# A change to a kernel

A Trainium2 kernel in raw Bass. Each change is traced through the code before it is run; then its result is given, and at the end why.

## The inputs

From the reference program:

~~~python
kernel_name = 'mk_prb_d1_jaxref_r8_b86ce2'
_drawn_inputs = setup_inputs
def setup_inputs(seed: int=0):
    np.random.seed(seed)
    _w = jnp.asarray
    def _L0_attn_setup():
        import jax, jax.numpy as jnp
        import numpy as np
        LN_EPS = 1e-05
        DENOM_EPS = 1e-06
        NUM_HEADS = 16
        def _layer_norm(x, gamma, beta):
            mu = jnp.mean(x, axis=-1, keepdims=True)
            var = jnp.mean(jnp.square(x - mu), axis=-1, keepdims=True)
            return (x - mu) * jax.lax.rsqrt(var + LN_EPS) * gamma + beta
        key = jax.random.key(seed)
        k1, k2, k3 = jax.random.split(key, 3)
        B, L, D = (4, 512, 128)
        x = jax.random.normal(k1, (B, L, D), dtype=jnp.float32)
        gamma = jnp.ones((D,), dtype=jnp.float32)
        beta = jnp.zeros((D,), dtype=jnp.float32)
        Wqkv = jax.random.normal(k2, (D, 3 * D), dtype=jnp.float32) / np.sqrt(D)
        Wout = jax.random.normal(k3, (D, D), dtype=jnp.float32) / np.sqrt(D)
        return {'x': x, 'gamma': gamma, 'beta': beta, 'Wqkv': Wqkv, 'Wout': Wout}
    _L0_attn_in = _L0_attn_setup()
    def _L0_ffn_setup():
        import jax, jax.numpy as jnp
        import numpy as np
        B, C, D = (2, 256, 128)
        I = 256
        E, K = (8, 2)
        CF = 1.25
        key = jax.random.key(seed)
        k1, k2, k3, k4 = jax.random.split(key, 4)
        scale = 0.02
        return {'hidden_states': jax.random.normal(k1, (B, C, D), jnp.float32), 'Wg': jax.random.normal(k2, (E, D), jnp.float32) * scale, 'W1': jax.random.normal(k3, (E, D, 2 * I), jnp.float32) * scale, 'W2': jax.random.normal(k4, (E, I, D), jnp.float32) * scale}
    _L0_ffn_in = _L0_ffn_setup()
    _d = {'L0_attn_x': _L0_attn_in['x'], 'L0_attn_gamma': _L0_attn_in['gamma'], 'L0_attn_beta': _L0_attn_in['beta'], 'L0_attn_Wqkv': _L0_attn_in['Wqkv'], 'L0_attn_Wout': _L0_attn_in['Wout'], 'L0_ffn_Wg': _L0_ffn_in['Wg'], 'L0_ffn_W1': _L0_ffn_in['W1'], 'L0_ffn_W2': _L0_ffn_in['W2']}
    _x0 = _d['L0_attn_x']
    _d['L0_attn_x'] = jax.random.normal(jax.random.fold_in(jax.random.key(seed), 1), (2, 1024, 128), dtype=_x0.dtype)
    del _x0
    return _d
def setup_inputs(seed=0):
    import zlib
    import numpy as np
    out = dict(_drawn_inputs(seed))
    spreads = {'L0_attn_gamma': (1.0, 0.6), 'L0_attn_beta': (0.0, 0.492)}
    factors = {'L0_ffn_Wg': 8.0, 'L0_ffn_W1': 8.0, 'L0_ffn_W2': 8.0}
    for name, (base, spread) in spreads.items():
        noise = np.random.default_rng([zlib.crc32(name.encode()), seed]).standard_normal(out[name].shape)
        drawn = base * np.exp(spread * noise) if base else spread * noise
        out[name] = jnp.asarray(drawn.astype(out[name].dtype))
    for name, factor in factors.items():
        out[name] = (out[name] * factor).astype(out[name].dtype)
    return out
~~~

## The kernel

This version passes the check below. Parts that the changes do not touch are left out, as marked.

~~~python
from contextlib import ExitStack
import concourse.bass as bass
from concourse import mybir
F32 = mybir.dt.float32
F32R = mybir.dt.float32r
F16 = mybir.dt.float16
BF16 = mybir.dt.bfloat16
I32 = mybir.dt.int32
ALU = mybir.AluOpType
ACT = mybir.ActivationFunctionType
AX = mybir.AxisListType
P = 128
LN_EPS = 1e-5
DENOM_EPS = 1e-6
HEADS = 16
TOP_K = 2
CAPACITY_FACTOR = 1.25
GROUP = 4
DENSE = 1
EARLY = 2
KV_LAG = 4
RESULTS_AT = 2
HALVES = 2
W1_IN_QKV = {4: 1}
LOW_IN_QKV = {6: 1}
W1_IN_STEP = {(0, 0): 2, (1, 0): 3, (3, 0): 4, (5, 0): 5, (7, 0): 6, (9, 0): 7}
LOW_IN_STEP = {(0, 1): 2, (2, 1): 3, (4, 1): 4, (6, 1): 5, (8, 1): 6, (10, 1): 7}
SUMS_IN_STEP = {(1, 1): ("first", 0), (2, 1): ("first", 1), (3, 1): ("first", 2), (4, 1): ("first", 3),
                (5, 1): ("early", 0), (7, 1): ("early", 1)}
DROPPED = 16384.0
PARTS = ((0, 3), (3, 2))
TOKEN, RANKS, GATES, ROW = 128, 129, 131, 136
def moe_attention_block(nc, x, gamma, beta, wqkv, wout, wg_t, w1, w2, out):
    B, L, D = x.shape
    N = B * L
    E, _, F2 = w1.shape
    F = F2 // 2
    T = N // P
    G = T // GROUP
    TB = L // P
    CAP = int(N * TOP_K * CAPACITY_FACTOR / E)
    ST = CAP // P
    R = E - DENSE
    RT = R * ST
    HD = D // HEADS
    FC = F // P
    QKV = 3 * D
    KVW = D + HEADS
    assert D == P and CAP % P == 0 and sum(n for _, n in PARTS) == ST and N <= 2048 and FC == 2
    TH = T // HALVES
    GH = G // HALVES
    assert TOKEN == D and DENSE == 1
    routed_steps = [(e, j0, nj) for e in range(DENSE, E) for j0, nj in PARTS]
    all_token_steps = [(e, g * GROUP, GROUP, None) for e in range(DENSE) for g in range(G)]
    steps = [(e, j0, nj, r) for r, (e, j0, nj) in enumerate(routed_steps)] + all_token_steps[EARLY:]
    S = len(steps)
    step_of_routed = [s for s in range(S) if steps[s][3] is not None]
    first_dense = len(routed_steps)
    U = T // 2
    pieces = []
    for u in range(U + 2):
        pieces += ([("numerators", u)] if u < U else []) \
            + ([("transposes", u - 1)] if 0 <= u - 1 < U else []) \
            + ([("projection", u - 2)] if u >= 2 else [])
    sum_tiles, sums_with = [], {}
    def note_sum(name, tiles):
        sum_tiles.append(tiles)
        sums_with[name] = len(sum_tiles)
    for kind, u in pieces:
        if kind == "projection":
            note_sum((kind, u), (2 * u, 2 * u + 1))
    for s in range(S):
        for c in range(FC):
            if (s, c) in SUMS_IN_STEP:
                kind, i = SUMS_IN_STEP[s, c]
                if kind == "first":
                    note_sum((kind, i), tuple(range(i * GROUP, (i + 1) * GROUP)))
                else:
                    for j in range(GROUP):
                        note_sum((kind, i), (all_token_steps[i][1] + j,))
        if s >= 1 and steps[s - 1][3] is None:
            for j in range(GROUP):
                note_sum(("step", s - 1), (steps[s - 1][1] + j,))
    for j in range(GROUP):
        note_sum(("step", S - 1), (steps[-1][1] + j,))
    for k in range(TOP_K):
        for g in range(G):
            note_sum(("choice", k, g), tuple(range(g * GROUP, (g + 1) * GROUP)))
    for g in range(G):
        note_sum(("last", g), tuple(range(g * GROUP, (g + 1) * GROUP)))
    def earlier_sum(index, tiles):
        return max([i + 1 for i in range(index) if set(sum_tiles[i]) & set(tiles)], default=0)
    x_tiles = x.rearrange("b (t p) d -> p (b t) d", p=P)
    out_tiles = out.rearrange("b (t p) d -> p (b t) d", p=P)
    x_slots = nc.dram_tensor("x_slots", [R * CAP + TOP_K * N, ROW], F32).ap()
    x_slots_tiles = x_slots[0:R * CAP, :].rearrange("(r j p) w -> p r j w", p=P, j=ST)
    y_rows = nc.dram_tensor("y_rows", [TOP_K * N + 2 * CAP, D], F32).ap()
    y_last = nc.dram_tensor("y_last", [TOP_K * N + 2 * CAP, D], F32).ap()
    y_rows_tiles = y_rows[0:TOP_K * N, :].rearrange("(t p) d -> p t d", p=P)
    y_last_tiles = y_last[0:N, :].rearrange("(t p) d -> p t d", p=P)
    with ExitStack() as ctx:
        def sb(name, shape, dt=F32):
            return ctx.enter_context(nc.sbuf_tensor(name, shape, dt))
        def sem(name):
            return ctx.enter_context(nc.semaphore(name))
        xs = sb("xs", [P, T, D])
        acc = xs
        xa = sb("xa", [P, T, ROW])
        xn = xa[:, :, 0:D]
        xT_hi = sb("xT_hi", [P, N], F32R)
        xT_lo = sb("xT_lo", [P, N], F32R)
        w1_raw = sb("w1_raw", [P, E, F2])
        w1_hi = sb("w1_hi", [P, E, F2], F32R)
        w1_lo = sb("w1_lo", [P, E, F2], F32R)
        w2_sb = sb("w2_sb", [P, E, FC, D])
        wqkv_sb = sb("wqkv_sb", [P, QKV])
        wqkv_hi = sb("wqkv_hi", [P, QKV], F32R)
# ... lines 118 to 159 left out
        gate_dense = sb("gate_dense", [P, T])
# ... lines 161 to 167 left out
        xg_lo = [sb(f"xg_lo{i}", [P, 3 * P], F32R) for i in range(2)]
        y_early = sb("y_early", [P, EARLY, GROUP * P])
        gelu = [sb(f"gelu{i}", [P, GROUP * P]) for i in range(2)]
        hid = [sb(f"hid{i}", [P, FC, GROUP * P]) for i in range(2)]
        pre = sb("pre", [P, T, 2 * D])
        wqkv_g, beta_cols = (pre[:, 0:2, :].rearrange("p t n -> p (t n)")[:, a:b] for a, b in ((0, QKV), (QKV, QKV + P)))
# ... lines 174 to 185 left out
        bank_x = [ctx.enter_context(nc.psum_tensor(f"bank_x{i}", [P, 512], F32)) for i in range(2)]
        bank_h = [ctx.enter_context(nc.psum_tensor(f"bank_h{i}", [P, 512], F32)) for i in range(4)]
        bank_y = ctx.enter_context(nc.psum_tensor("bank_y", [P, 512], F32))
        bank_a = ctx.enter_context(nc.psum_tensor("bank_a", [P, 512], F32))
# ... lines 190 to 271 left out
        def _(sp):
# ... lines 273 to 275 left out
            def load_w1(i):
                sp.dma_start(w1_raw[:, 2 * i:2 * i + 2, :],
                             w1[2 * i:2 * i + 2].rearrange("e p n -> p e n")).then_inc(w1_in[i], 16)
# ... lines 279 to 297 left out
            for i in range(2):
                sp.wait_ge(y_stored[i], 16 * ST * len(range(i, R - 1, 2)))
            for k in range(TOP_K):
                for g in range(G):
# ... lines 302 to 314 left out
        def _(pool):
            count = [0]
            def link(ins):
                count[0] += 1
                ins.then_inc(pool_step, 1)
                pool.wait_ge(pool_step, count[0])
# ... lines 321 to 356 left out
            for h in range(HALVES):
                pool.wait_ge(xn_act_ready, (h + 1) * GH)
                for k in range(TOP_K):
# ... lines 360 to 362 left out
                    for t in range(h * TH, (h + 1) * TH):
                        nc.gpsimd.indirect_dma_start(
                            x_slots, bass.IndirectOffsetOnAxis(ap=slot_i[:, k, t:t + 1], axis=0), xa[:, t, :], None,
                        ).then_inc(rows_out, 16)
            pool.wait_ge(zeros_stored, 16 * (TOP_K + 1))
            for r in range(R):
                if 2 <= r < R - 1:
                    pool.wait_ge(y_stored[r % 2], 16 * ST * (r // 2))
                pool.wait_ge(target_ready, r + 1)
                for i, (j0, nj) in enumerate(PARTS):
                    pool.wait_ge(y_evac, len(PARTS) * r + i + 1)
                    for n in range(r * ST + j0, r * ST + j0 + nj):
                        nc.gpsimd.indirect_dma_start(
                            y_rows if r < R - 1 else y_last,
                            bass.IndirectOffsetOnAxis(ap=target_i[:, n:n + 1], axis=0), rows[:, n, 0:D], None,
                        ).then_inc(y_stored[r % 2] if r < R - 1 else y_last_stored, 16)
        @block.scalar
        def _(act):
# ... lines 381 to 385 left out
            def root(g):
                act.wait_ge(mv_ready, g + 1)
                nc.scalar.activation(std1[:, g * GROUP:(g + 1) * GROUP], mv[:, g * GROUP:(g + 1) * GROUP, 1],
                                     ACT.Sqrt, bias=eps[:, 0:1]).then_inc(std1_ready, 1)
            def normalise(g):
                act.wait_ge(nmi_ready, g + 1)
                for t in range(g * GROUP + 2, (g + 1) * GROUP):
                    ins = nc.scalar.activation(xn[:, t, :], xs[:, t, :], ACT.Identity, scale=inv1[:, t:t + 1],
                                               bias=nmi[:, t:t + 1])
                ins.then_inc(xn_act_ready, 1)
            def transposed(g):
                act.wait_ge(xT_raw, g + 1)
                nc.scalar.activation(xT[:, g * 512:(g + 1) * 512], bank_x[g % 2][:, :],
                                     ACT.Copy).then_inc(xT_ready, 1)
            def upper_transposed(g):
                act.wait_ge(xT_ready, g + 1)
                nc.scalar.activation(xT_hi[:, g * 512:(g + 1) * 512], xT[:, g * 512:(g + 1) * 512],
                                     ACT.Copy).then_inc(xT_hi_ready, 1)
            def upper_w1(e):
                act.wait_ge(w1_in[e // 2], 16)
                nc.scalar.activation(w1_hi[:, e, :], w1_raw[:, e, :], ACT.Copy).then_inc(w1_hi_ready, 1)
            act.wait_ge(eps_ready, 1)
            nc.scalar.activation(unused[:, :], eps[:, :], ACT.Sqrt)
            def early_gelus(i, c):
                act.wait_ge(early_up, FC * i + c + 1)
                if i >= 1:
                    act.wait_ge(early_hid, FC * (i - 1) + c + 1)
                nc.scalar.activation(gelu[c][:, :], bank_h[2 * c][:, :], ACT.Gelu).then_inc(early_gelu, 1)
            def gap_power(h):
                act.wait_ge(gap_ready, h + 1)
                nc.scalar.activation(gap_exp[:, h * TH:(h + 1) * TH], gap[:, h * TH:(h + 1) * TH],
                                     ACT.Exp).then_inc(gap_exp_ready, 1)
# ... lines 418 to 447 left out
            def scaled_values(t):
                nc.scalar.activation(val[:, t, 0:D], bank_h[t % 4][:, 2 * D:QKV], ACT.Copy,
                                     scale=inv2[:, t:t + 1]).then_inc(val_ready, 1)
            def early_evacuate(i):
                act.wait_ge(early_down, i + 1)
                nc.scalar.activation(y_early[:, i, :], bank_x[i][:, :], ACT.Copy).then_inc(early_y, 1)
            def queries_transposed(g):
                act.wait_ge(qT_raw, g + 1)
                nc.scalar.activation(qT[:, g * 512:(g + 1) * 512], bank_x[g % 2][:, :],
                                     ACT.Copy).then_inc(qT_ready, 1)
            early_evacuate(0)
            for u in range(U):
                act.wait_ge(pre_ready, 2 * u + 2)
                nc.scalar.activation(expo[:, 2 * u:2 * u + 2, :], pre[:, 2 * u:2 * u + 2, :], ACT.Exp,
                                     bias=minus_one[:, 0:1]).then_inc(exp_ready, 1)
                scaled_values(2 * u)
                scaled_values(2 * u + 1)
                if u == 1:
                    early_evacuate(1)
                if u in W1_IN_QKV:
                    upper_w1(W1_IN_QKV[u])
                if u >= 3 and u % 2 == 1:
                    queries_transposed(u // 2 - 1)
            queries_transposed(G - 1)
            def attention_piece(kind, u):
                if kind == "transposes":
                    act.wait_ge(attT_raw, u + 1)
                    if u >= 2:
                        act.wait_ge(proj_raw, u - 1)
                    nc.scalar.activation(attT[u % 2][:, :], bank_x[1][:, 0:2 * P],
                                         ACT.Copy).then_inc(attT_ready, 1)
            def split_rows(s):
                r = steps[s][3]
                cols = steps[s][2] * P
                act.wait_ge(xg_raw, r + 1)
                if r >= 2:
                    act.wait_ge(up_done, FC * (step_of_routed[r - 2] + 1))
                nc.scalar.activation(xg_hi[r % 2][:, 0:cols], bank_x[0][:, 0:cols],
                                     ACT.Copy).then_inc(xg_hi_ready, 1)
            def evacuate(s):
                e, j0, nj, r = steps[s]
                if r is None:
                    return
                act.wait_ge(gate_ready, e - DENSE + 1)
                act.wait_ge(down_done, s + 1)
                for j in range(nj):
                    n = (e - DENSE) * ST + j0 + j
                    ins = nc.scalar.activation(rows[:, n, 0:D], bank_y[:, j * D:(j + 1) * D], ACT.Copy,
                                               scale=gate_slot[:, n:n + 1])
                ins.then_inc(y_evac, 1)
            for piece in pieces:
                attention_piece(*piece)
            nc.scalar.activation(unused[:, :], eps[:, :], ACT.Gelu)
            split_rows(0)
            for s in range(S):
                cols = steps[s][2] * P
                if s == first_dense:
                    evacuate(s - 1)
                for c in range(FC):
                    i = FC * s + c
                    act.wait_ge(up_done, i + 1)
                    if i >= 2:
                        act.wait_ge(hid_ready, i - 1)
                    nc.scalar.activation(gelu[i % 2][:, 0:cols], bank_h[2 * c][:, 0:cols],
                                         ACT.Gelu).then_inc(gelu_ready, 1)
                    if (s, c) in W1_IN_STEP:
                        upper_w1(W1_IN_STEP[s, c])
                    if c == 0 and s + 1 < S and steps[s + 1][3] is not None:
                        split_rows(s + 1)
                if s >= 1 and s != first_dense:
                    evacuate(s - 1)
        @block.vector
        def _(dve):
            count = [0]
            def link(ins):
                count[0] += 1
                ins.then_inc(dve_step, 1)
                dve.wait_ge(dve_step, count[0])
            nc.vector.memset(eps[:], LN_EPS).then_inc(eps_ready, 1)
            nc.vector.memset(minus_one[:], -1.0)
            nc.vector.memset(val[:, :, D:D + 2], 1.0)
            def statistics(g):
                dve.wait_ge(x_in[g], 16)
                for t in range(g * GROUP, (g + 1) * GROUP):
                    ins = nc.vector.bn_stats(stats[:, t, :], xs[:, t, :])
                link(ins)
                for t in range(g * GROUP, (g + 1) * GROUP):
                    ins = nc.vector.bn_aggr(mv[:, t, :], stats[:, t, :])
                ins.then_inc(mv_ready, 1)
            def normalise(g):
                t0, t1 = g * GROUP, (g + 1) * GROUP
                dve.wait_ge(std1_ready, g + 1)
                link(nc.vector.reciprocal(inv1[:, t0:t1], std1[:, t0:t1]))
                nc.vector.scalar_tensor_tensor(nmi[:, t0:t1], mv[:, t0:t1, 0], -1.0, inv1[:, t0:t1],
                                               ALU.mult, ALU.mult).then_inc(nmi_ready, 1)
                for t in range(t0, t0 + 2):
                    ins = nc.vector.tensor_scalar(xn[:, t, :], xs[:, t, :], mv[:, t, 0:1], inv1[:, t:t + 1],
                                                  ALU.subtract, ALU.mult)
                ins.then_inc(xn_ready, 1)
            statistics(0)
            statistics(1)
            normalise(0)
            statistics(2)
            normalise(1)
            dve.wait_ge(small_in, 16 * 5)
            nc.vector.tensor_copy(beta_cols, beta_sb[:, 0:1].broadcast_to((P, P))).then_inc(wsmall_ready, 1)
            statistics(3)
            normalise(2)
            normalise(3)
            link(nc.vector.tensor_tensor(var2[:, :], mv[:, :, 1], inv1[:, :], ALU.mult))
            nc.vector.tensor_tensor(var2[:, :], var2[:, :], inv1[:, :], ALU.mult).then_inc(var2_ready, 1)
            link(nc.vector.tensor_scalar(wqkv_g, wqkv_sb[:, :], gamma_sb[:, 0:1], None, ALU.mult))
            link(nc.vector.tensor_copy(wqkv_hi[:, :], wqkv_g))
            nc.vector.tensor_tensor(wqkv_lo[:, :], wqkv_g, wqkv_hi[:, :].bitcast(F32),
                                    ALU.subtract).then_inc(wsmall_ready, 1)
            def of_half(ap, h):
                return ap[:, h * TH:(h + 1) * TH]
            def over_experts(ap):
                return ap.unsqueeze(2).broadcast_to((P, TH, E))
            def choose(h):
                scores = logits = logit_bank[h]
                for k in range(TOP_K):
                    first = of_half(xa, h)[:, :, RANKS + k]
                    link(nc.vector.tensor_reduce(of_half(top[k], h), scores, AX.X, ALU.max))
                    if k == 1:
# ... lines 573 to 575 left out
                    link(nc.vector.tensor_tensor(of_half(eq, h), of_half(eq, h), of_half(rank, h), ALU.mult))
                    link(nc.vector.tensor_reduce(first, of_half(eq, h), AX.X, ALU.max))
                    link(nc.vector.tensor_tensor(of_half(chosen[:, k, :, :], h), of_half(eq, h), over_experts(first),
                                                 ALU.is_equal))
                    if k == 0:
# ... lines 581 to 585 left out
            def gates(h):
                dve.wait_ge(gap_exp_ready, h + 1)
                link(nc.vector.tensor_scalar(of_half(gate_sum, h), of_half(gap_exp, h), 1.0, None, ALU.add))
                link(nc.vector.reciprocal(of_half(gate0, h), of_half(gate_sum, h)))
                nc.vector.tensor_copy(of_half(xa, h)[:, :, GATES], of_half(gate0, h))
                nc.vector.tensor_tensor(of_half(xa, h)[:, :, GATES + 1], of_half(gate0, h), of_half(gap_exp, h), ALU.mult).then_inc(gates_ready, 1)
            def slots(h):
# ... lines 593 to 597 left out
                for k in range(TOP_K):
# ... lines 599 to 601 left out
                    nc.vector.tensor_tensor(of_half(slot_i[:, k, :], h), of_half(slot[:, k, :], h),
                                            of_half(no_slot[:, k, :], h), ALU.min).then_inc(slots_ready, 1)
                nc.vector.tensor_scalar(of_half(kept, h), before[:, :, 0], float(CAP), None,
                                        ALU.is_lt).then_inc(kept_ready, 1)
            def lower_transposed(g):
                dve.wait_ge(xT_hi_ready, g + 1)
                nc.vector.tensor_tensor(xT_lo[:, g * 512:(g + 1) * 512], xT[:, g * 512:(g + 1) * 512],
                                        xT_hi[:, g * 512:(g + 1) * 512].bitcast(F32),
                                        ALU.subtract).then_inc(xT_late_ready, 1)
            def lower_w1(e):
                dve.wait_ge(w1_hi_ready, e + 1)
                nc.vector.tensor_tensor(w1_lo[:, e, :], w1_raw[:, e, :], w1_hi[:, e, :].bitcast(F32),
                                        ALU.subtract).then_inc(w1_lo_ready, 1)
            def early_hidden(i, c):
                dve.wait_ge(early_gelu, FC * i + c + 1)
                nc.vector.tensor_tensor(hid[i % 2][:, c, :], gelu[c][:, :], bank_h[2 * c + 1][:, :],
                                        ALU.mult).then_inc(early_hid, 1)
# ... lines 619 to 636 left out
            def queries_keys(t):
                dve.wait_ge(qkv_raw, t + 1)
                nc.vector.scalar_tensor_tensor(pre[:, t, :], bank_h[t % 4][:, 0:2 * D], inv2[:, t:t + 1],
                                               bias[:, 0:2 * D], ALU.mult, ALU.add).then_inc(pre_ready, 1)
            def elu(u):
                dve.wait_ge(exp_ready, u + 1)
                nc.vector.scalar_tensor_tensor(pre[:, 2 * u:2 * u + 2, :], expo[:, 2 * u:2 * u + 2, :], 1.0,
                                               pre[:, 2 * u:2 * u + 2, :], ALU.min, ALU.max).then_inc(qk_ready, 1)
# ... lines 645 to 654 left out
            def before_sum(tiles):
                if earlier_sum(sums[0], tiles):
                    dve.wait_ge(acc_added, earlier_sum(sums[0], tiles))
                sums[0] += 1
            def add_rows(name, g, arrived, came):
                group = slice(g * GROUP, (g + 1) * GROUP)
                dve.wait_ge(arrived, 16)
                before_sum(tuple(range(g * GROUP, (g + 1) * GROUP)))
                nc.vector.tensor_tensor(acc[:, group, :], acc[:, group, :], came[:, group, :],
                                        ALU.add).then_inc(acc_added, 1)
            def attention_piece(kind, u):
                if kind == "numerators":
                    dve.wait_ge(att_raw, u + 1)
                    both = numerator_bank[u % 2][:, 0:2 * KVW].rearrange("p (t c) -> p t c", t=2)
                    link(nc.vector.tensor_scalar(den[:, :, :], both[:, :, D:KVW], DENOM_EPS, None, ALU.add))
                    link(nc.vector.reciprocal(den_inv[:, :, :], den[:, :, :]))
                    if u >= 2:
                        dve.wait_ge(attT_raw, u - 1)
                    nc.vector.tensor_tensor(
                        att[u % 2][:, :, :].rearrange("p t (h c) -> p t h c", h=HEADS),
                        both[:, :, 0:D].rearrange("p t (h c) -> p t h c", h=HEADS),
                        den_inv[:, :, :].unsqueeze(3).broadcast_to((P, 2, HEADS, HD)), ALU.mult).then_inc(att_ready, 1)
                elif kind == "projection":
                    dve.wait_ge(proj_raw, u + 1)
                    before_sum((2 * u, 2 * u + 1))
                    nc.vector.tensor_tensor(acc[:, 2 * u:2 * u + 2, :], acc[:, 2 * u:2 * u + 2, :],
                                            bank_x[0][:, 0:2 * D].rearrange("p (t d) -> p t d", t=2),
                                            ALU.add).then_inc(acc_added, 1)
            def add_first(g):
                group = slice(g * GROUP, (g + 1) * GROUP)
                dve.wait_ge(xn_act_ready, g + 1)
                before_sum(tuple(range(g * GROUP, (g + 1) * GROUP)))
                nc.vector.tensor_tensor(acc[:, group, :], acc[:, group, :], xn[:, group, :],
                                        ALU.add).then_inc(acc_added, 1)
            def dense_gates():
                link(nc.vector.tensor_tensor(gate_dense[:, :], chosen[:, 0, :, 0], xa[:, :, GATES], ALU.mult))
                link(nc.vector.tensor_tensor(gate_part[:, :], chosen[:, 1, :, 0], xa[:, :, GATES + 1], ALU.mult))
                link(nc.vector.tensor_tensor(gate_dense[:, :], gate_dense[:, :], gate_part[:, :], ALU.add))
                link(nc.vector.tensor_tensor(gate_dense[:, :], gate_dense[:, :], kept[:, :], ALU.mult))
            def add_early(i):
                _, t0, nt, _ = all_token_steps[i]
                dve.wait_ge(early_y, i + 1)
                for j in range(nt):
                    before_sum((t0 + j,))
                    nc.vector.scalar_tensor_tensor(
                        acc[:, t0 + j, :], y_early[:, i, j * D:(j + 1) * D], gate_dense[:, t0 + j:t0 + j + 1],
                        acc[:, t0 + j, :], ALU.mult, ALU.add).then_inc(acc_added, 1)
            def states():
                dve.wait_ge(const_ready, 2)
                dve.wait_ge(kv_added, B)
                for b in range(B):
                    kv = bank_y[:, b * (D + 2):(b + 1) * (D + 2)]
                    link(nc.vector.tensor_scalar(v_bias[b], bias[:, 2 * D:QKV], kv[:, D:D + 1], None, ALU.mult))
                    link(nc.vector.tensor_tensor(v_bias[b], v_bias[b], kv[:, 0:D], ALU.add))
                    nc.vector.tensor_tensor(state[b][:, 0:D], v_bias[b], head_block[:, :], ALU.mult)
                    nc.vector.tensor_scalar(state[b][:, D:KVW], head_cols[:, :], kv[:, D:D + 1], None,
                                            ALU.mult).then_inc(state_ready, 1)
            def split_rows(s):
                r = steps[s][3]
                cols = steps[s][2] * P
                dve.wait_ge(xg_hi_ready, r + 1)
                nc.vector.tensor_tensor(xg_lo[r % 2][:, 0:cols], bank_x[0][:, 0:cols],
                                        xg_hi[r % 2][:, 0:cols].bitcast(F32),
                                        ALU.subtract).then_inc(xg_lo_ready, 1)
            def slot_targets(e):
                tiles = slice((e - DENSE) * ST, (e - DENSE + 1) * ST)
                if e < E - 1:
                    link(nc.vector.tensor_scalar(choice_row[:, tiles], rows[:, tiles, RANKS + 1], float(E - e), float(N),
                                                 ALU.is_equal, ALU.mult))
                    ins = nc.vector.tensor_tensor(target_i[:, tiles], choice_row[:, tiles], rows[:, tiles, TOKEN], ALU.add)
                else:
                    ins = nc.vector.tensor_copy(target_i[:, tiles], rows[:, tiles, TOKEN])
                ins.then_inc(target_ready, 1)
            def slot_gates(e):
                first = (e - DENSE) * ST
                dve.wait_ge(rows_in[e - DENSE], 16)
                link(nc.vector.scalar_tensor_tensor(
                    gate_pair[:, first:first + ST, :], rows[:, first:first + ST, RANKS:RANKS + TOP_K], float(E - e),
                    rows[:, first:first + ST, GATES:GATES + TOP_K], ALU.is_equal, ALU.mult))
                nc.vector.tensor_reduce(gate_slot[:, first:first + ST], gate_pair[:, first:first + ST, :],
                                        AX.X, ALU.add).then_inc(gate_ready, 1)
            def add_dense(s):
                _, t0, nt, r = steps[s]
                if r is not None:
                    return
                dve.wait_ge(down_done, s + 1)
                for j in range(nt):
                    before_sum((t0 + j,))
                    nc.vector.scalar_tensor_tensor(
                        acc[:, t0 + j, :], bank_y[:, j * D:(j + 1) * D], gate_dense[:, t0 + j:t0 + j + 1],
                        acc[:, t0 + j, :], ALU.mult, ALU.add).then_inc(acc_added, 1)
            states()
            for piece in pieces:
                attention_piece(*piece)
            split_rows(0)
            slot_gates(steps[0][0])
            slot_targets(steps[0][0])
            for s in range(S):
                cols = steps[s][2] * P
                for c in range(FC):
                    i = FC * s + c
                    dve.wait_ge(gelu_ready, i + 1)
                    if c == 0 and s >= 2:
                        dve.wait_ge(down_done, s - 1)
                    nc.vector.tensor_tensor(hid[s % 2][:, c, 0:cols], gelu[i % 2][:, 0:cols],
                                            bank_h[2 * c + 1][:, 0:cols], ALU.mult).then_inc(hid_ready, 1)
                    if c == 0 and s + 1 < S and steps[s + 1][3] is not None:
                        split_rows(s + 1)
                        if steps[s + 1][1] == 0:
                            slot_gates(steps[s + 1][0])
                            slot_targets(steps[s + 1][0])
                    if (s, c) in LOW_IN_STEP:
                        lower_w1(LOW_IN_STEP[s, c])
                    if (s, c) in SUMS_IN_STEP:
                        kind, n = SUMS_IN_STEP[s, c]
                        if kind == "first":
                            add_first(n)
                        else:
                            if n == 0:
                                dense_gates()
                            add_early(n)
                if s >= 1:
                    add_dense(s - 1)
            add_dense(S - 1)
            for k in range(TOP_K):
                for g in range(G):
                    add_rows(("choice", k, g), g, fetched_in[k][g], fetched[:, k, :, :])
            for g in range(G):
                add_rows(("last", g), g, last_in[g], fetched_last)
        @block.tensor
        def _(pe):
            def product(dst, halves):
                (a_hi, a_lo), (b_hi, b_lo) = halves
                nc.tensor.matmul(dst, a_lo, b_hi, start=True, stop=False)
                nc.tensor.matmul(dst, a_hi, b_lo, start=False, stop=False)
                return nc.tensor.matmul(dst, a_hi, b_hi, start=False, stop=True)
            def x_halves(t):
                return xT_hi[:, t * P:(t + 1) * P], xT_lo[:, t * P:(t + 1) * P]
            def transpose_group(g):
                pe.wait_ge(xn_ready, g + 1)
                pe.wait_ge(xn_act_ready, g + 1)
                if g >= 2:
                    pe.wait_ge(xT_ready, g - 1)
                for j in range(GROUP):
                    ins = nc.tensor.transpose(bank_x[g % 2][:, j * P:(j + 1) * P], xn[:, g * GROUP + j, :],
                                              ident[:, :])
                ins.then_inc(xT_raw, 1)
            def logits_group(g):
                pe.wait_ge(xT_ready, g + 1)
                h = g // GH
                for t in range(g * GROUP, (g + 1) * GROUP):
                    ins = nc.tensor.matmul(logit_bank[h][:, t - h * TH, :], xT[:, t * P:(t + 1) * P], wg_sb[:, :],
                                           start=True, stop=True)
                if g % GH == GH - 1:
                    ins.then_inc(logits_ready, 1)
            def earlier_choices(h):
                pe.wait_ge(assigned_ready, h + 1)
                before = before_bank[h]
                t0 = h * TH
                nc.tensor.matmul(before, earlier[:, :], assigned[:, t0:t0 + TH, :], start=True, stop=False)
                for t in range(t0 + TH - 1):
                    first = max(t + 1, t0)
                    ins = nc.tensor.matmul(before[:, first - t0:, :], ones_bf[:, :],
                                           assigned[:, t:t + 1, :].broadcast_to((P, t0 + TH - first, E)),
                                           start=False, stop=(t == t0 + TH - 2))
                ins.then_inc(before_ready, 1)
            pe.wait_ge(ident_ready, 1)
            transpose_group(0)
            transpose_group(1)
            pe.wait_ge(wsmall_ready, 1)
# ... lines 825 to 828 left out
            def wait_halves(g):
                if g == 0:
                    pe.wait_ge(xT_first_ready, 1)
                else:
                    pe.wait_ge(xT_late_ready, g)
            def qkv_tile(t):
                wait_halves(t // GROUP)
                if t >= 4:
                    pe.wait_ge(val_ready, t - 3)
                product(bank_h[t % 4][:, 0:QKV], (x_halves(t), (wqkv_hi[:, :], wqkv_lo[:, :]))).then_inc(qkv_raw, 1)
            def early_product(i, c, h):
                e, t0, _, _ = all_token_steps[i]
                right = xT_hi[:, t0 * P:(t0 + GROUP) * P], xT_lo[:, t0 * P:(t0 + GROUP) * P]
                if h == 0:
                    pe.wait_ge(w1_first_ready, 1)
                    wait_halves(t0 // GROUP)
                    if i >= 1:
                        pe.wait_ge(early_gelu, FC * (i - 1) + c + 1)
                        pe.wait_ge(early_hid, FC * (i - 1) + c + 1)
                first = h * F + c * P
                left = w1_hi[:, e, first:first + P], w1_lo[:, e, first:first + P]
                ins = product(bank_h[2 * c + h][:, :], (left, right))
                if h == 1:
                    ins.then_inc(early_up, 1)
            def early_results(i):
                e = all_token_steps[i][0]
                pe.wait_ge(early_hid, FC * (i + 1))
                pe.wait_ge(w2_in[min(e // 2, 1)], 16)
                for j in range(GROUP):
                    for c in range(FC):
                        ins = nc.tensor.matmul(bank_x[i][:, j * D:(j + 1) * D], hid[i][:, c, j * P:(j + 1) * P],
                                               w2_sb[:, e, c, :], start=(c == 0), stop=(c == FC - 1))
                ins.then_inc(early_down, 1)
            early_product(0, 0, 0)
# ... lines 863 to 872 left out
            earlier_choices(1)
            for c in range(FC):
                for h in range(2):
                    early_product(1, c, h)
            early_results(0)
            pe.wait_ge(wsmall_ready, 2)
            pe.wait_ge(early_gelu, FC * EARLY)
            pe.wait_ge(early_hid, FC * EARLY)
            def kv_tile(t):
                b = t // TB
                if t == 0:
                    pe.wait_ge(kept_ready, HALVES)
                pe.wait_ge(qk_ready, t // 2 + 1)
                pe.wait_ge(val_ready, t + 1)
                ins = nc.tensor.matmul(bank_y[:, b * (D + 2):(b + 1) * (D + 2)], pre[:, t, D:2 * D], val[:, t, :],
                                       start=(t % TB == 0), stop=(t % TB == TB - 1))
                if t % TB == TB - 1:
                    ins.then_inc(kv_added, 1)
            def queries(g):
                if g >= 2:
                    pe.wait_ge(qT_ready, g - 1)
                else:
                    pe.wait_ge(early_y, EARLY)
                for j in range(GROUP):
                    ins = nc.tensor.transpose(bank_x[g % 2][:, j * P:(j + 1) * P], pre[:, g * GROUP + j, 0:D],
                                              ident[:, :])
                ins.then_inc(qT_raw, 1)
# ... lines 900 to 911 left out
            bank_x0_read = [(qT_ready, G)]
            def attention_piece(kind, u):
                if kind == "numerators":
                    if u == 0:
                        pe.wait_ge(state_ready, B)
                    pe.wait_ge(qT_ready, u // 2 + 1)
                    if u >= 2:
                        pe.wait_ge(att_ready, u - 1)
                    for i in range(2):
                        t = 2 * u + i
                        ins = nc.tensor.matmul(numerator_bank[u % 2][:, i * KVW:(i + 1) * KVW], qT[:, t * P:(t + 1) * P],
                                               state[t // TB][:, :], start=True, stop=True)
                    ins.then_inc(att_raw, 1)
                elif kind == "transposes":
                    pe.wait_ge(att_ready, u + 1)
                    if u >= 1:
                        pe.wait_ge(attT_ready, u)
                    else:
                        pe.wait_ge(qT_ready, G)
                    for i in range(2):
                        ins = nc.tensor.transpose(bank_x[1][:, i * P:(i + 1) * P], att[u % 2][:, i, :], ident[:, :])
                    ins.then_inc(attT_raw, 1)
                else:
                    pe.wait_ge(attT_ready, u + 1)
                    pe.wait_ge(*bank_x0_read[0])
                    bank_x0_read[0] = (acc_added, sums_with["projection", u])
                    for i in range(2):
                        ins = nc.tensor.matmul(bank_x[0][:, i * D:(i + 1) * D], attT[u % 2][:, i * P:(i + 1) * P],
                                               wout_sb[:, :], start=True, stop=True)
                    ins.then_inc(proj_raw, 1)
            def transpose_slots(s):
                e, j0, nj, r = steps[s]
                if j0 == 0:
                    pe.wait_ge(rows_in[e - DENSE], 16)
                pe.wait_ge(*bank_x0_read[0])
                bank_x0_read[0] = (xg_lo_ready, r + 1)
                for j in range(nj):
                    n = (e - DENSE) * ST + j0 + j
                    ins = nc.tensor.transpose(bank_x[0][:, j * P:(j + 1) * P], rows[:, n, 0:D], ident[:, :])
                ins.then_inc(xg_raw, 1)
            def up(s):
                e, j0, nj, r = steps[s]
                cols = nj * P
                if r is None:
                    right = xT_hi[:, j0 * P:j0 * P + cols], xT_lo[:, j0 * P:j0 * P + cols]
                else:
                    pe.wait_ge(xg_lo_ready, r + 1)
                    right = xg_hi[r % 2][:, 0:cols], xg_lo[r % 2][:, 0:cols]
                if e >= 1:
                    pe.wait_ge(w1_lo_ready, e)
                for c in range(FC):
                    if c == 1 and s + 1 < S and steps[s + 1][3] is not None:
                        transpose_slots(s + 1)
                    if s >= 1:
                        pe.wait_ge(gelu_ready, FC * (s - 1) + c + 1)
                        pe.wait_ge(hid_ready, FC * (s - 1) + c + 1)
                    for i, first in enumerate((c * P, F + c * P)):
                        left = w1_hi[:, e, first:first + P], w1_lo[:, e, first:first + P]
                        ins = product(bank_h[2 * c + i][:, 0:cols], (left, right))
                        if i == 1:
                            ins.then_inc(up_done, 1)
            def down(s):
                e, _, nj, _ = steps[s]
                pe.wait_ge(hid_ready, FC * (s + 1))
                if s >= 1:
                    if steps[s - 1][3] is not None:
                        pe.wait_ge(y_evac, steps[s - 1][3] + 1)
                    else:
                        pe.wait_ge(acc_added, sums_with["step", s - 1])
                else:
                    pe.wait_ge(att_ready, U)
                pe.wait_ge(w2_in[min(e // 2, 1)], 16)
                for j in range(nj):
                    for c in range(FC):
                        ins = nc.tensor.matmul(bank_y[:, j * D:(j + 1) * D], hid[s % 2][:, c, j * P:(j + 1) * P],
                                               w2_sb[:, e, c, :], start=(c == 0), stop=(c == FC - 1))
                ins.then_inc(down_done, 1)
            for piece in pieces:
                attention_piece(*piece)
            pe.wait_ge(val_ready, T)
            transpose_slots(0)
            for s in range(S):
                if s == first_dense:
                    down(s - 1)
                up(s)
                if s >= 1 and s != first_dense:
                    down(s - 1)
            down(S - 1)
def kernel(L0_attn_x, L0_attn_gamma, L0_attn_beta, L0_attn_Wqkv, L0_attn_Wout, L0_ffn_Wg, L0_ffn_W1, L0_ffn_W2):
    import numpy as np
    import concourse.bacc as bacc
    from concourse.bass_utils import run_bass_kernel_spmd
    laid_out = {
        "x": L0_attn_x,
        "gamma": np.asarray(L0_attn_gamma).reshape(-1, 1),
        "beta": np.asarray(L0_attn_beta).reshape(-1, 1),
        "wqkv": L0_attn_Wqkv,
        "wout": L0_attn_Wout,
        "wg_t": np.asarray(L0_ffn_Wg).T,
        "w1": L0_ffn_W1,
        "w2": L0_ffn_W2,
    }
    nc = bacc.Bacc("TRN2", target_bir_lowering=False, num_devices=1)
    arrays, args = {}, []
    for name, a in laid_out.items():
        a = np.ascontiguousarray(a)
        arrays[f"in_{name}"] = a
        args.append(nc.dram_tensor(f"in_{name}", a.shape, mybir.dt.from_np(a.dtype), kind="ExternalInput").ap())
    shape = np.asarray(L0_attn_x).shape
    args.append(nc.dram_tensor("out_block", shape, F32, kind="ExternalOutput").ap())
    moe_attention_block(nc, *args)
    r = run_bass_kernel_spmd(nc, [arrays], core_ids=[0])
    return r.results[0]["out_block"]
~~~

## The check

Each version is built for the chip and then run in the instruction-level simulator with its race detector on. The run must end, and the outputs must be finite and agree with the reference within bounds. A version can fail by a data race, a semaphore race, a deadlock, NaN or inf, wrong values, a read of memory that it has not written, or a refusal by the build. The simulator fills memory that was never written with NaN and refuses most reads of bytes that still belong to an earlier tile.

## Change 1, to the kernel above

~~~diff
--- before.py
+++ after.py
@@ -23,10 +23,11 @@
 HALVES = 2
 W1_IN_QKV = {4: 1}
 LOW_IN_QKV = {6: 1}
-W1_IN_STEP = {(0, 0): 2, (1, 0): 3, (3, 0): 4, (5, 0): 5, (7, 0): 6, (9, 0): 7}
-LOW_IN_STEP = {(0, 1): 2, (2, 1): 3, (4, 1): 4, (6, 1): 5, (8, 1): 6, (10, 1): 7}
-SUMS_IN_STEP = {(1, 1): ("first", 0), (2, 1): ("first", 1), (3, 1): ("first", 2), (4, 1): ("first", 3),
-                (5, 1): ("early", 0), (7, 1): ("early", 1)}
+W1_IN_STEP = {(0, 1): 2, (2, 0): 3, (4, 0): 4, (6, 0): 5, (8, 0): 6, (10, 0): 7}
+LOW_IN_STEP = {(1, 1): 2, (3, 1): 3, (5, 1): 4, (7, 1): 5, (9, 1): 6, (11, 1): 7}
+SUMS_IN_STEP = {(2, 1): ("first", 0), (3, 1): ("first", 1), (4, 1): ("first", 2), (5, 1): ("first", 3),
+                (6, 1): ("early", 0), (8, 1): ("early", 1)}
+FRONT = 1
 DROPPED = 16384.0
 PARTS = ((0, 3), (3, 2))
 TOKEN, RANKS, GATES, ROW = 128, 129, 131, 136
@@ -52,16 +53,20 @@
     assert TOKEN == D and DENSE == 1
     routed_steps = [(e, j0, nj) for e in range(DENSE, E) for j0, nj in PARTS]
     all_token_steps = [(e, g * GROUP, GROUP, None) for e in range(DENSE) for g in range(G)]
-    steps = [(e, j0, nj, r) for r, (e, j0, nj) in enumerate(routed_steps)] + all_token_steps[EARLY:]
+    steps = all_token_steps[EARLY:EARLY + FRONT] + [(e, j0, nj, r) for r, (e, j0, nj) in enumerate(routed_steps)] \
+        + all_token_steps[EARLY + FRONT:]
     S = len(steps)
     step_of_routed = [s for s in range(S) if steps[s][3] is not None]
-    first_dense = len(routed_steps)
+    first_dense = FRONT + len(routed_steps)
     U = T // 2
     pieces = []
     for u in range(U + 2):
         pieces += ([("numerators", u)] if u < U else []) \
             + ([("transposes", u - 1)] if 0 <= u - 1 < U else []) \
             + ([("projection", u - 2)] if u >= 2 else [])
+    pieces_at = {}
+    for i, piece in enumerate(pieces):
+        pieces_at.setdefault((0, i * FC * 2 // len(pieces) // 2, i * FC * 2 // len(pieces) % 2), []).append(piece)
     sum_tiles, sums_with = [], {}
     def note_sum(name, tiles):
         sum_tiles.append(tiles)
@@ -495,24 +500,25 @@
                     ins = nc.scalar.activation(rows[:, n, 0:D], bank_y[:, j * D:(j + 1) * D], ACT.Copy,
                                                scale=gate_slot[:, n:n + 1])
                 ins.then_inc(y_evac, 1)
-            for piece in pieces:
-                attention_piece(*piece)
             nc.scalar.activation(unused[:, :], eps[:, :], ACT.Gelu)
-            split_rows(0)
             for s in range(S):
                 cols = steps[s][2] * P
                 if s == first_dense:
                     evacuate(s - 1)
                 for c in range(FC):
                     i = FC * s + c
+                    for piece in pieces_at.get((s, c, 0), []):
+                        attention_piece(*piece)
                     act.wait_ge(up_done, i + 1)
                     if i >= 2:
                         act.wait_ge(hid_ready, i - 1)
                     nc.scalar.activation(gelu[i % 2][:, 0:cols], bank_h[2 * c][:, 0:cols],
                                          ACT.Gelu).then_inc(gelu_ready, 1)
+                    for piece in pieces_at.get((s, c, 1), []):
+                        attention_piece(*piece)
                     if (s, c) in W1_IN_STEP:
                         upper_w1(W1_IN_STEP[s, c])
-                    if c == 0 and s + 1 < S and steps[s + 1][3] is not None:
+                    if c == (1 if s < FRONT else 0) and s + 1 < S and steps[s + 1][3] is not None:
                         split_rows(s + 1)
                 if s >= 1 and s != first_dense:
                     evacuate(s - 1)
@@ -744,21 +750,21 @@
                         acc[:, t0 + j, :], bank_y[:, j * D:(j + 1) * D], gate_dense[:, t0 + j:t0 + j + 1],
                         acc[:, t0 + j, :], ALU.mult, ALU.add).then_inc(acc_added, 1)
             states()
-            for piece in pieces:
-                attention_piece(*piece)
-            split_rows(0)
-            slot_gates(steps[0][0])
-            slot_targets(steps[0][0])
+            dense_gates()
             for s in range(S):
                 cols = steps[s][2] * P
                 for c in range(FC):
                     i = FC * s + c
+                    for piece in pieces_at.get((s, c, 0), []):
+                        attention_piece(*piece)
                     dve.wait_ge(gelu_ready, i + 1)
                     if c == 0 and s >= 2:
                         dve.wait_ge(down_done, s - 1)
                     nc.vector.tensor_tensor(hid[s % 2][:, c, 0:cols], gelu[i % 2][:, 0:cols],
                                             bank_h[2 * c + 1][:, 0:cols], ALU.mult).then_inc(hid_ready, 1)
-                    if c == 0 and s + 1 < S and steps[s + 1][3] is not None:
+                    for piece in pieces_at.get((s, c, 1), []):
+                        attention_piece(*piece)
+                    if c == (1 if s < FRONT else 0) and s + 1 < S and steps[s + 1][3] is not None:
                         split_rows(s + 1)
                         if steps[s + 1][1] == 0:
                             slot_gates(steps[s + 1][0])
@@ -770,8 +776,6 @@
                         if kind == "first":
                             add_first(n)
                         else:
-                            if n == 0:
-                                dense_gates()
                             add_early(n)
                 if s >= 1:
                     add_dense(s - 1)
@@ -960,7 +964,7 @@
                 if e >= 1:
                     pe.wait_ge(w1_lo_ready, e)
                 for c in range(FC):
-                    if c == 1 and s + 1 < S and steps[s + 1][3] is not None:
+                    if c == 1 and s + 1 < S and steps[s + 1][3] is not None and s >= FRONT:
                         transpose_slots(s + 1)
                     if s >= 1:
                         pe.wait_ge(gelu_ready, FC * (s - 1) + c + 1)
@@ -970,6 +974,8 @@
                         ins = product(bank_h[2 * c + i][:, 0:cols], (left, right))
                         if i == 1:
                             ins.then_inc(up_done, 1)
+                        for piece in pieces_at.get((s, c, i), []):
+                            attention_piece(*piece)
             def down(s):
                 e, _, nj, _ = steps[s]
                 pe.wait_ge(hid_ready, FC * (s + 1))
@@ -986,16 +992,15 @@
                         ins = nc.tensor.matmul(bank_y[:, j * D:(j + 1) * D], hid[s % 2][:, c, j * P:(j + 1) * P],
                                                w2_sb[:, e, c, :], start=(c == 0), stop=(c == FC - 1))
                 ins.then_inc(down_done, 1)
-            for piece in pieces:
-                attention_piece(*piece)
             pe.wait_ge(val_ready, T)
-            transpose_slots(0)
             for s in range(S):
                 if s == first_dense:
                     down(s - 1)
                 up(s)
                 if s >= 1 and s != first_dense:
                     down(s - 1)
+                if s == FRONT - 1:
+                    transpose_slots(s + 1)
             down(S - 1)
 def kernel(L0_attn_x, L0_attn_gamma, L0_attn_beta, L0_attn_Wqkv, L0_attn_Wout, L0_ffn_Wg, L0_ffn_W1, L0_ffn_W2):
     import numpy as np
~~~

### Trace

1. The diff, hunk by hunk.
 - Constants: `W1_IN_STEP`, `LOW_IN_STEP` and `SUMS_IN_STEP` move later; `FRONT = 1`.
 - Step list: one dense step goes in front, `first_dense` becomes 15, and `pieces_at` spreads the attention pieces over step 0.
 - ACT: pieces move around the Gelu of step 0; `split_rows(1)` moves to c = 1 of step 0.
 - DVE: pieces are spread likewise; `dense_gates()` runs straight after `states()`; the first `split_rows`, `slot_gates` and `slot_targets` run in step 0.
 - PE: `up(0)` runs before and between pieces; `transpose_slots(1)` follows it.
 - Touched: bank_h, bank_x, bank_y, numerator banks, hid, gelu, gate_dense. No new buffer or semaphore.

2. Shapes. N = 2048, T = 16, G = 4, U = 8, CAP = 640, ST = 5, R = 7. `steps[0]` is (0, 8, 4, None); steps 1 to 14 have r = 0 to 13; `steps[15]` is (0, 12, 4, None). There are 24 pieces, so `i * 4 // 24` is i // 6 and every slot gets six:
 - slot (0,0): N0 N1 T0 N2 T1 P0
 - slot (0,1): N3 T2 P1 N4 T3 P2
 - slot (1,0): N5 T4 P3 N6 T5 P4
 - slot (1,1): N7 T6 P5 T7 P6 P7

 All 24 are issued once, on all three engines.

3. Do the three queues agree on order? PE issues bank_h[0], slot (0,0), bank_h[1] with up_done 1, slot (0,1), bank_h[2], slot (1,0), bank_h[3] with up_done 2, slot (1,1). ACT and DVE run slot (0,0), then the c = 0 Gelu or product, slot (0,1), slot (1,0), the c = 1 Gelu or product, slot (1,1). In slot (0,0), N2 on PE needs att_ready 1, T1 needs attT_ready 1, P0 needs attT_ready 1; all come from pieces that precede ACT's `up_done` wait and DVE's `gelu_ready` wait. In slot (0,1), T3 needs att_ready 4 from DVE's N3, after a Gelu that needs only up_done 1, already issued. In slot (1,0), T4 on ACT waits proj_raw 3, P2 of the previous slot, and T5 waits proj_raw 4, P3 just before it. In slot (1,1), T7 needs att_ready 8 from N7, which DVE reaches after gelu_ready 2, fed by up_done 2. No cycle.

4. May `up(0)` write bank_h so early? Its last readers are `scaled_values` and `queries_keys`. `pe.wait_ge(val_ready, T)` still stands before the loop. `queries_keys` feeds `pre_ready`, on which ACT's exponential waits before `exp_ready`; `elu` then raises `qk_ready`, on which `kv_tile` waits. The call loop for `kv_tile` is left out, but `states` needs kv_added 4, so every batch's last tile runs. Closed by those waits.

5. Are the operands of `up(0)` written? w1_hi and w1_lo of expert 0 were awaited by `w1_first_ready`. Columns 1024 to 1535 of xT_hi and xT_lo were awaited by `wait_halves(2)` in the qkv tiles. `e >= 1` is false, so no w1_lo_ready wait is needed.

6. Does a piece inside `up` disturb an open accumulation group? Each piece follows a finished `product`, whose last matmul has stop=True. Pieces write bank_x[0], bank_x[1] and the numerator banks. The definition of `numerator_bank` is left out; `down(0)` waiting for att_ready U before writing bank_y fits bank_y being one of them. The printed lines show no link to bank_h.

7. gelu and hid in step 0. ACT writes gelu[0] after up_done 1; PE had waited for all `early_hid` before that, so the early readers are done. DVE writes hid[0] after gelu_ready 1, which follows up_done 1 on PE, later than `early_results(0)` in PE's in-order matmul stream. Closed by the up_done and gelu_ready chain.

8. `dense_gates` used to follow a `rows_in` wait; does losing it leave its DVE reads unordered? The Trainium skill (VectorE page) warns that a same-engine read after write needs a semaphore. The gate columns of xa and `kept` are written in `gates` and `slots` without `link`. But `states()` issues later DVE instructions through `link`, whose wait completes after them on the strict FIFO queue; `kept_ready` also returns through PE and `kv_added`. `chosen` is linked at its write. Its four instructions are linked among themselves, so gate_dense is finished before `add_dense(0)`.

9. bank_x[0]. The emission-time state runs (qT_ready, 4), then P0 to P7, and `transpose_slots(1)` waits acc_added for P7, which is 8. It then leaves (xg_lo_ready, 1), which `transpose_slots(2)` awaits in `up(1)` at c = 1. ACT and DVE run `split_rows(1)` after slot (1,1), as PE does. Step 1 then starts on xg_lo_ready 1. Agreed.

10. Sum counts. Projections take 1 to 8. On DVE `add_dense(0)` closes step 1, before the ("first", 0) sum at (2,1); `note_sum` gives it 9 to 12 in the same place. `down(1)` waits acc_added 12. DVE's `add_dense(0)` needs down_done 1, issued after `up(1)`, which needs only hid_ready 2. PE `down(1)` comes after `up(2)`, which needs hid_ready 4, set before `add_dense(0)`. No cycle, and bank_y is read before it is rewritten.

11. bank_y at step 0: `down(0)` runs after `up(1)` and takes the `else` branch, att_ready 8, so the numerators are read. ACT's `evacuate(0)` returns for r None. `evacuate(1)` at s = 2 waits gate_ready 1 (DVE, s = 0, c = 1) and down_done 2. `down(2)` then waits y_evac 1.

12. Weight split deadlines. Expert e has steps 2e − 1 and 2e. Lower halves: expert 2 at (1,1) for step 3, expert 4 at (5,1) for step 7, expert 7 at (11,1) for step 13. Uppers come earlier: expert 2 at (0,1), expert 7 at (10,0). The order is still 2 to 7, so the counts match.

13. xg reuse: for r = 2, `step_of_routed[0]` is 1, so ACT waits up_done 4, and at s = 2, c = 0 it has already waited for 5. Tail: s = 15 runs `down(14)` before `up(15)`; y_evac 13 comes from `evacuate(13)` at ACT's s = 14, and `evacuate(14)` opens ACT's s = 15. `down(15)` waits y_evac 14, and `add_dense(15)` down_done 16. These close.

14. Left out: the definitions of v_bias, state, att, rows, fetched and gate_part, and most of SP's waits. If one of those shares bytes with gelu or hid, the new overlap would matter; no printed line shows that.

15. Forecast: no fault is met on the printed lines. The riskiest new access is the early `dense_gates` read, closed by the `link` calls in `states()`; next is the bank_h write in `up(0)`, closed by `val_ready` and the `qk_ready` chain. The residue is unseen aliasing. A pass is expected.

Verdict before the run: it passes the check (chance of passing: 83 in 100).

### Result

The version passed the check. It also gave the right result on a Trainium2 chip.

## Why change 1 passed

A near version read memory that it had not written, or went out of bounds:

~~~text
RuntimeError: Attempt to read data for sbuf tensor gate_dense (id: 59) accessed memory that's uninitialized
~~~

From that version to this one:

~~~diff
--- before.py
+++ after.py
@@ -751,4 +751,5 @@
                         acc[:, t0 + j, :], ALU.mult, ALU.add).then_inc(acc_added, 1)
             states()
+            dense_gates()
             for s in range(S):
                 cols = steps[s][2] * P
@@ -776,6 +777,4 @@
                             add_first(n)
                         else:
-                            if n == 0:
-                                dense_gates()
                             add_early(n)
                 if s >= 1:
~~~

`FRONT = 1` makes `steps[0]` the dense step (0, 8, 4, None). So `add_dense(0)`, called at the end of s = 1, scales `bank_y` by `gate_dense[:, t0 + j:t0 + j + 1]` for tiles 8 to 11. In the passing kernel the in-loop dense steps were last, s = 14 and 15, so `dense_gates()` at (5, 1) came well before their sums.

The near version keeps `if n == 0: dense_gates()` in the sums branch. With the new `SUMS_IN_STEP`, ("early", 0) stands at (6, 1), five steps after the first reader on the same engine. Its message names `gate_dense` as uninitialized. It does not name the reading instruction; likely it is the first `scalar_tensor_tensor` of `add_dense(0)`, the earliest printed reader.

The line that keeps this version right is `dense_gates()` straight after `states()`. By then `chosen`, the gate columns of `xa` and `kept` have been issued on the same engine, and `states()` has passed its `kv_added` wait and its `link` calls. The deciding rule comes from the code and the message: the writer must be issued before the first reader.

The trace in hindsight. The forecast was right. Step 8 decided it: the four linked instructions finish "before `add_dense(0)`", which is exactly what the near version lacks.

Step 4 is false in "`states` needs kv_added 4": the wait is `kv_added, B`, and the inputs replace x by shape (2, 1024, 128), so B is 2 and the value is 2. Its conclusion that each batch's last tile runs still holds. Step 10 says too much in "needs only hid_ready 2": `up(1)` also waits for `xg_lo_ready`, `w1_lo_ready` and `gelu_ready`. On DVE `split_rows(1)`, which raises `xg_lo_ready`, comes before `add_dense(0)`, so its finding of no cycle stands.

Steps 4 and 5 lean on left-out call loops, step 6 on the unprinted `numerator_bank`, and step 8 partly on left-out lines of `slots`. The result settles, for this run, the doubt of step 14 about unseen aliasing and the ordering doubt of step 8. The chip gave the right result as well.

To carry over. When a step is moved to the front of a schedule, list every buffer its later stages read, including side factors such as a gate, and check that each writer, especially one keyed to another step's index, is issued before the new first reader.
